# A change to a kernel

A Trainium2 kernel in raw Bass. Each change is traced through the code before it is run; then its result is given, and at the end why.

## The inputs

From the reference program:

~~~python
kernel_name = 'mk_decoder_preln_d4_seqx_r8_1fc3be'
~~~

The reference program's inputs, by name, type and shape:

~~~text
x: float32 [4, 256, 256]
ctx_1024: float32 [4, 256, 128]
fside_BxS2xS2_0: float32 [4, 256, 256]
fside_BxSx2_0: float32 [4, 256, 2]
L0_attn_norm_w: float32 [256]
L0_attn_in_proj_w: float32 [6448, 256]
L0_attn_conv_w: float32 [3072, 4]
L0_attn_conv_b: float32 [3072]
L0_attn_dt_bias: float32 [48]
L0_attn_A_log: float32 [48]
L0_attn_D_param: float32 [48]
L0_attn_inner_norm_w: float32 [3072]
L0_attn_out_proj_w: float32 [256, 3072]
L0_attn_conv_state: float32 [1, 3072, 3]
L0_attn_ssm_state: float32 [1, 48, 128, 64]
L0_xattn_Wq: float32 [128, 128]
L0_xattn_bq: float32 [128]
L0_xattn_Wk: float32 [128, 128]
L0_xattn_bk: float32 [128]
L0_ffn_gate_w: float32 [256, 64]
L0_ffn_gate_proj: float32 [64, 256, 96]
L0_ffn_up_proj: float32 [64, 256, 96]
L0_ffn_down_proj: float32 [64, 96, 256]
L1_attn_Wq: float32 [256, 256]
L1_attn_bq: float32 [256]
L1_attn_Wk: float32 [256, 256]
L1_attn_bk: float32 [256]
L1_attn_Wv: float32 [256, 256]
L1_attn_bv: float32 [256]
L1_attn_Wo: float32 [256, 256]
L1_attn_bo: float32 [256]
L1_xattn_in_proj_w: float32 [256, 128]
L1_xattn_conv_w: float32 [256, 4]
L1_xattn_conv_b: float32 [256]
L1_xattn_x_proj_w: float32 [40, 256]
L1_xattn_dt_proj_w: float32 [256, 8]
L1_xattn_dt_proj_b: float32 [256]
L1_xattn_A_log: float32 [256, 16]
L1_xattn_D: float32 [256]
L1_ffn_weight: float32 [256, 256]
L1_ffn_bias: float32 [256]
L2_attn_Wq: float32 [256, 256]
L2_attn_Wk: float32 [64, 256]
L2_attn_Wv: float32 [64, 256]
L2_attn_Wo: float32 [256, 256]
L2_ffn_w_r: float32 [256]
L2_ffn_b_r: float32 []
L2_ffn_w1: float32 [256, 1024]
L2_ffn_b1: float32 [1024]
L2_ffn_w2: float32 [1024, 256]
L2_ffn_b2: float32 [256]
L3_attn_W_in: float32 [8224, 256]
L3_attn_W_out: float32 [256, 2048]
L3_attn_gamma: float32 [2048]
L3_attn_beta: float32 [2048]
L3_attn_D: float32 [32, 64]
L3_xattn_Wq: float32 [256, 256]
L3_xattn_Wkv: float32 [128, 512]
L3_xattn_Wout: float32 [256, 256]
L3_xattn_bout: float32 [256]
L3_ffn_wg: float32 [256, 8]
L3_ffn_w1: float32 [8, 128, 256]
L3_ffn_w2: float32 [8, 256, 128]
~~~

## The kernel

This version passes the check below. Parts that the changes do not touch are left out, as marked.

~~~python
from contextlib import ExitStack
import numpy as np
import concourse.bass as bass
from concourse import mybir
F32 = mybir.dt.float32
BF16 = mybir.dt.bfloat16
ALU = mybir.AluOpType
ACT = mybir.ActivationFunctionType
AX = mybir.AxisListType.X
P = 128
B = 4
S = 256
D = 256
KT = D // P
ST = S // P
NT = B * ST
CTX = 128
LN_EPS = 1e-5
NEG = -1e30
EXP_LN = "natural_log_exp_and_others"
# ... lines 21 to 27 stand in the diff
SEM_START = 246
SEM_CHUNK = 252
class Programs:
    def __init__(self, nc):
        self.nc = nc
    def __enter__(self):
        return self
    def __exit__(self, *exc):
        return False
    def tensor(self, program):
        program(self.nc.tensor)
    def vector(self, program):
        program(self.nc.vector)
    def scalar(self, program):
        program(self.nc.scalar)
    def gpsimd(self, program):
        program(self.nc.gpsimd)
    def sync(self, program):
        program(self.nc.sync)
class Stage:
    passed = 0
    arrived = None
    cleared = None
    def __init__(self, nc, name, repeats=False):
        self.nc, self.name, self.stack, self.sems, self.repeats = nc, name, ExitStack(), [], repeats
# ... lines 53 to 56 left out
    def sem(self, *names):
        new = [self.nc.alloc_semaphore(f"{self.name}_{n}", num=self.base + len(self.sems) + i)
               for i, n in enumerate(names)]
        self.sems += new
        return new if len(new) > 1 else new[0]
    def sbuf(self, name, shape, dtype=F32):
        return self.stack.enter_context(self.nc.sbuf_tensor(f"{self.name}_{name}", shape, dtype))
    def psum(self, name, shape, dtype=F32):
        return self.stack.enter_context(self.nc.psum_tensor(f"{self.name}_{name}", shape, dtype))
# ... lines 66 to 68 left out
    def __exit__(self, *exc):
        if exc[0] is None:
            if self.repeats:
                self.nc.all_engine_barrier(sems_to_clear=range(self.base, self.base + len(self.sems)))
            elif self.opened:
                self.leave()
            for s in self.sems:
# ... lines 76 to 78 left out
    def leave(self):
        nc, arrived, cleared = self.nc, Stage.arrived, Stage.cleared
        for engine in (nc.tensor, nc.vector, nc.scalar, nc.sync):
            if Stage.passed:
                engine.wait_ge(cleared, Stage.passed)
# ... lines 84 to 88 left out
        if self.sems:
            nc.gpsimd.sem_clear(range(self.base, self.base + len(self.sems)))
        nc.gpsimd.sem_inc(cleared, 1)
# ... lines 92 to 104 left out
def normalize_rms(nc, g, loads, late, residual):
    res, xn, xT = g["res"], g["xn"], g["xT"]
    H = NT // 2
    with Stage(nc, f"ln{g['stage']}") as st:
# ... lines 109 to 118 left out
        with st.block() as block:
            @block.sync
            def _(sp):
                sp.dma_start(norm_w[:, :], g["in"]["norm_w"]).then_inc(loaded, 16)
                for to, of, sem in late[:2]:
# ... lines 124 to 126 left out
                for to, of, sem in late[2:]:
# ... lines 128 to 197 left out
def normalize(nc, g, loads=(), early=None, ones_in=(), mix=None, ahead=0, fill=(0, 0, 0)):
    res, xn, xT = g["res"], g["xn"], g["xT"]
    H = NT // 2
    stats, mv = g["stats"], g["mv"]
    with Stage(nc, f"ln{g['stage']}") as st:
# ... lines 203 to 212 left out
        with st.block() as block:
# ... lines 214 to 309 left out
            def _(act):
# ... lines 311 to 318 left out
                for h in range(2):
                    act.wait_ge(rstd, h + 1)
                    act.wait_ge(shifted, h + 1)
                    for t in (h * H + 2, h * H + 3):
                        nc.scalar.activation(xn[:, t, :], res[:, t, :], ACT.Identity, bias=shift[:, t:t + 1],
# ... lines 324 to 363 left out
def mamba2(nc, g):
    I = g["in"]
    with Stage(nc, "l0w") as wst:
# ... lines 367 to 372 left out
        w_sems = [nc.alloc_semaphore(f"l0_w{c}", num=SEM_CHUNK + c) for c in range(len(L0_CHUNKS))]
        late = [(w_in[:, :, 2 * L0_I:], I["l0_w_in"][:, :, 2 * L0_I:], w_sems[0])]
        last_in = []
        for c, js in enumerate(L0_CHUNKS):
            for c0 in (L0_I, 0):
                cols = slice(c0 + js[0] * P, c0 + (js[-1] + 1) * P)
                (late if c < 2 else last_in).append((w_in[:, :, cols], I["l0_w_in"][:, :, cols], w_sems[c]))
        normalize_rms(nc, g, [(heads[:, :], I["l0_heads"]), (chan[:, :, :], I["l0_chan"]),
                              (g["identb"][:, :], I["identb"]), (g["maskT"][:, :], I["maskT"]),
                              (g["mask"][:, :], I["mask"])],
                      late, residual)
        mamba2_stream(nc, g, w_in, w_out, h0, chan, heads, w_sems, last_in, residual)
def mamba2_stream(nc, g, w_in, w_out, h0, chan, heads, w_sems, last_in, residual):
    res, xT, xn, ident, maskT = g["res"], g["xT"], g["xn"], g["ident"], g["maskT"]
    I = g["in"]
# ... lines 388 to 391 left out
    CU, RC = 2, 3
# ... lines 393 to 420 left out
    for n in range(FIRST, END):
        for kind, there in (("unit", has(n - 2)), ("element", p_pe(n))):
# ... lines 423 to 431 left out
    with Stage(nc, "l0") as st:
# ... lines 433 to 459 left out
        py = st.psum("py", [P, 512])
# ... lines 461 to 486 left out
        with st.block() as block:
            @block.sync
            def _(sp):
                sp.dma_start(h0[:, :], I["l0_h0"]).then_inc(h0_in, 16)
                for b in range(B):
# ... lines 492 to 496 left out
                    for c in range(NC):
# ... lines 498 to 501 left out
                        units = slice(2 * CU * c, 2 * CU * (c + 1))
                        sp.dma_start(cumR[:, at % RC, :, :],
                                     g["l0_rows"][b % 2, 0, None, units, :].broadcast_to([P, 2 * CU, S])
                                     ).then_inc(rows_in[at % RC], 16)
                        for e in range(2):
                            heads2 = g["l0_rows"][b % 2, 1, units, :].rearrange("(c e) t -> e c t", e=2)[e]
# ... lines 508 to 523 left out
            def _(pe):
# ... lines 525 to 532 left out
                for n in range(FIRST, END):
# ... lines 534 to 543 left out
                    if has(u):
                        b, j = divmod(u, L0_J)
                        pt_free(pt_at["unit", n])
# ... lines 547 to 656 left out
            def _(act):
                nc.scalar.activation(neg_a[:, :], heads[:, 1:2], ACT.Exp).then_inc(neg_exp, 1)
                for n in range(FIRST, END):
# ... lines 660 to 665 left out
                    if has(n):
# ... lines 667 to 671 left out
                        nc.scalar.activation(acc[:, n % RA, :], px[:, n % 2, 0:S], ACT.Identity,
                                             bias=chan[:, n % L0_J, 4:5], scale=chan[:, n % L0_J, 3:4]
                                             ).then_inc(ident_done, 1)
                    u = n - 1
                    if has(u):
# ... lines 677 to 679 left out
                        nc.scalar.activation(sg[:, u % 2, :], th[:, :], ACT.Identity, bias=1.0).then_inc(sg_done, 1)
                    u = n - 2
                    if has(u):
                        act.wait_ge(pt_written, pt_at["unit", n] + 1)
# ... lines 684 to 695 left out
                        for e in range(2):
                            head = 2 * j + e
                            row = cumR[:, slot, 2 * (u % CU) + e, :]
                            last = nc.scalar.activation(dec[:, u % 2, e, 0:S], row, ACT.Relu,
                                                        bias=cum[:, b % 2, 0, head:head + 1])
# ... lines 701 to 727 left out
                    if i is not None:
# ... lines 729 to 731 left out
                        for k in range(2):
                            last = nc.scalar.activation(qk[:, i % 2, k, :], pp[:, k * S:(k + 1) * S], ACT.Identity,
                                                        bias=mix_b[:, k:k + 1])
                        last.then_inc(qk_done, 1)
                    i = mix_at(n, 1)
                    if i is not None:
# ... lines 738 to 740 left out
                        for k in range(KT):
                            nc.scalar.activation(att[:, i % 2, k, :], pE[:, i % 2, k * S:(k + 1) * S], ACT.Exp,
                                                 bias=fac[:, i % 2, 0, k:k + 1],
# ... lines 744 to 753 left out
                    if b is not None:
                        if 3 in ks:
                            if b >= 1:
                                act.wait_ge(cum_done, b)
                            nc.scalar.activation(dt[:, 0, :], pt[0:L0_H, S:2 * S], ACT.Identity,
                                                 bias=heads[:, 0:1]).then_inc(pt_read, 1)
# ... lines 760 to 785 left out
                    if (b is not None and 6 in ks) or (bn is not None and kn == 6):
                        if n > FIRST:
                            nc.scalar.preload_act_table_set(EXP_LN)
                        if b is not None:
                            act.wait_ge(dt_act, 3 * b + 2)
                            nc.scalar.activation(dt[:, 3, :], dt[:, 2, :], ACT.Ln, bias=1.0).then_inc(dt_act, 1)
# ... lines 792 to 856 left out
            def _(dve):
# ... lines 858 to 872 left out
                for n in range(FIRST, END):
# ... lines 874 to 915 left out
                    if has(v):
                        dve.wait_ge(hc_done, v + 1)
                        dve.wait_ge(xf_done, v + 1)
                        dve.wait_ge(pt_written, pt_at["unit", v + 2] + 1)
# ... lines 920 to 979 left out
def turn_over(nc, out, identb, maskT, n):
    for _ in range(n):
        nc.tensor.matmul(out, identb[:, :], maskT[:, None, :].broadcast_to([P, out.shape[1], P]), start=True, stop=True)
# ... lines 983 to 986 left out
def mixture(nc, g):
    res, xT, I = g["res"], g["xT"], g["in"]
    TOK = B * S
    with Stage(nc, "moe") as wst:
# ... lines 991 to 996 left out
        loads = [nc.alloc_semaphore(f"moe_loaded{r}", num=SEM_MOE + r) for r in range(MOE_RING)]
        normalize(nc, g, [(gate[:, :, :], I["moe_gate"])])
        with Stage(nc, "moee") as st:
            R, H, U, LAG, BEHIND = MOE_RING, 9, MOE_N, 3, 4
# ... lines 1001 to 1005 left out
            def pieces(e):
# ... lines 1007 to 1031 left out
            with st.block() as block:
# ... lines 1033 to 1058 left out
                def _(pe):
# ... lines 1060 to 1065 left out
                    for i in range(U + LAG):
                        if i < U:
                            pe.wait_ge(cast, i + 1)
                            for n, (ps, read, done) in enumerate(((pg, g_read, g_done), (pu, u_read, u_done))):
# ... lines 1070 to 1077 left out
                        if i >= LAG:
                            pe.wait_ge(h_done, i - LAG + 1)
                            for e in experts(i - LAG):
                                for q in range(4):
# ... lines 1082 to 1085 left out
                                    for t in range(2 * q, 2 * q + 2):
                                        parts = pieces(e)
                                        for n, (j, rows) in enumerate(parts):
                                            last = nc.tensor.matmul(
                                                po[:, t, :], hb[rows, j % H, t * P:(t + 1) * P], db[rows, j % H, :],
                                                start=(n == 0), stop=(n == len(parts) - 1))
# ... lines 1092 to 1195 left out
                            if j >= H:
                                dve.wait_ge(o_done, 4 * before(3 * ((j - H) // 3 + 1)))
                            nc.vector.tensor_tensor(hb[:, j % H, :], gb[:, j % 4, :], ub[:, j % 4, :],
                                                    ALU.mult).then_inc(h_done, 1)
                    for t in range(NT):
                        dve.wait_ge(rounded, t + 1)
                        nc.vector.tensor_tensor(res[:, t, :], res[:, t, :], accb[:, t, :], ALU.add)
TOK = B * S
HALF = TOK // 2
PIECES = 4
PAIRS = ((0, 0), (0, 1), (1, 0), (1, 1), (0, 2), (2, 0))
def head_parts(parts, H, HD):
    rows = min(P, H * HD)
    tiles = H * HD // rows
    flat = parts.rearrange("n w t -> n (w t)")[:, 0:H * HD * TOK]
    return flat.rearrange("n (b f w t) -> n b f w t", b=B, f=tiles, w=rows)
def load_rows(queue, stack, slot, parts, at, u, HD, done, part=slice(0, 1), of=1):
    n, f = stack.shape[2] // of, parts.shape[2] // of
    for c in range(len(PAIRS)):
        queue.dma_start(
# ... lines 1216 to 1223 stand in the diff
    heads, hd = vaug.shape[2], vaug.shape[3] - 1
    with Stage(nc, name) as st:
        qf = st.sbuf("qf", [P, 2, HALF])
        t1 = st.sbuf("t1", [P, HALF])
        rest = st.sbuf("rest", [P, HALF])
        parts = carried["pieces"]
        sent, first_in = carried["sent"], carried["first_in"]
        pm = st.psum("pm", [P, 2, 512])
        pw = st.psum("pw", [P, 2, 512])
        pv = st.psum("pv", [P, 2, 512])
        proj, taken, qf_done, split_done, v_chain, v_proj, v_done = st.sem(
            "proj", "taken", "qf_done", "split_done", "v_chain", "v_proj", "v_done")
        rotated, first_done = st.sem("rotated", "first_done")
        cleared, tables_in = st.sem("cleared", "tables_in")
        def srcs(src, k, cols):
            return src[:, k, cols] if src.shape[1] > 1 else src[:, 0, cols]
        with st.block() as block:
            @block.tensor
            def _(pe):
                for u in steps:
                    if u < len(units):
                        (w, ws, bias, tables, src, out), half = units[u]
                        cols = slice(half * HALF, (half + 1) * HALF)
                        if u >= 2:
                            pe.wait_ge(taken, u - 1)
                        for weight, ps in ((w, pm), (ws, pw)):
                            if weight is None:
                                continue
                            kts = weight.shape[1]
                            for k in range(kts):
                                last = nc.tensor.matmul(ps[0:weight.shape[2], u % 2, :], weight[:, k, :],
                                                        srcs(src, k, cols), start=(k == 0), stop=(k == kts - 1))
                        last.then_inc(proj, 1)
                    if u < NT:
                        if u >= 2:
                            pe.wait_ge(v_done, u - 1)
                        kts = vw.shape[1]
# ... lines 1261 to 1265 left out
            def _(act):
                slots = [(stack, n) for n in range(stacks[0].shape[1]) for stack in stacks]
                def clear(stack, n):
                    flat = stack[:, n, :, :].rearrange("p h t -> p (h t)").bitcast(F32)
                    nc.scalar.activation(flat, g["ones"][:, 0:1].broadcast_to([P, flat.shape[1]]), ACT.Copy,
                                         scale=0.0).then_inc(cleared, 1)
                clear(*slots[0])
                clear(*slots[1])
                for u in steps:
                    if u < len(units):
                        (w, ws, bias, tables, src, out), half = units[u]
                        width = w.shape[2]
                        if rotary:
                            act.wait_ge(rotated, u + 1)
                            if u >= PIECES:
                                act.wait_ge(sent[u % PIECES], 32 * (u // PIECES))
                            nc.scalar.copy(parts[0:width, u % PIECES, 0, :], qf[0:width, u % 2, :]).then_inc(first_done, 1)
                        else:
                            act.wait_ge(proj, u + 1)
                            if u >= 2:
                                act.wait_ge(split_done, u - 1)
                            nc.scalar.activation(qf[0:width, u % 2, :], pm[0:width, u % 2, :], ACT.Identity,
                                                 bias=0.0 if bias is None else bias).then_inc(taken, 1)
                    if u < NT and vb is None:
                        act.wait_ge(v_proj, u + 1)
                        nc.scalar.copy(vaug[:, u, :, 0:hd], pv[:, u % 2, 0:heads * hd].rearrange(
                            "p (h d) -> p h d", d=hd)).then_inc(v_done, 1)
                    if u + 2 < len(slots):
                        clear(*slots[u + 2])
            @block.gpsimd
            def _(pool):
                nc.gpsimd.memset(vaug[:, :, :, hd:hd + 1], 1.0)
# ... lines 1298 to 1309 stand in the diff
                def add_v(t):
                    dve.wait_ge(v_proj, t + 1)
                    nc.vector.tensor_tensor(
                        vaug[:, t, :, 0:hd], pv[:, t % 2, 0:heads * hd].rearrange("p (h d) -> p h d", d=hd),
                        vb.rearrange("p (h d) -> p h d", d=hd), ALU.add).then_inc(v_done, 1)
                if tables_of:
                    dve.wait_ge(tables_in, 16 * len(tables_of))
                def table(a, width, half):
                    if a.shape[1] == S:
                        return a[0:width, None, :].broadcast_to([width, HALF // S, S])
                    return a[0:width, half * HALF:(half + 1) * HALF].rearrange("p (b s) -> p b s", s=S)
                def by_s(a):
                    return a.rearrange("p (b s) -> p b s", s=S)
                def rotate(u):
                    (w, ws, bias, tables, src, out), half = units[u]
                    width = w.shape[2]
                    now = qf[0:width, u % 2, :]
                    dve.wait_ge(proj, u + 1)
                    if u >= 1:
                        dve.wait_ge(rotated, u)
                    link(nc.vector.tensor_tensor(by_s(t1[0:width, :]), by_s(pm[0:width, u % 2, :]),
                                                 table(tables[0], width, half), ALU.mult))
                    nc.vector.tensor_tensor(by_s(now), by_s(pw[0:width, u % 2, :]),
                                            table(tables[1], width, half), ALU.mult).then_inc(taken, 1)
                    dve.wait_ge(taken, u + 1)
                    nc.vector.tensor_tensor(now, now, t1[0:width, :], ALU.add).then_inc(rotated, 1)
                def split(u):
                    (w, ws, bias, tables, src, out), half = units[u]
                    width = w.shape[2]
                    now = qf[0:width, u % 2, :]
                    r, part = rest[0:width, :], [parts[0:width, u % PIECES, n, :] for n in range(3)]
# ... lines 1341 to 1344 left out
                    if u >= 1:
                        dve.wait_ge(split_done, u)
                    if u >= PIECES:
                        dve.wait_ge(sent[u % PIECES], 32 * (u // PIECES))
                    if not rotary:
                        nc.vector.tensor_copy(part[0], now).then_inc(first_done, 1)
                        dve.wait_ge(first_done, u + 1)
                    link(nc.vector.tensor_tensor(r, now, part[0], ALU.subtract))
                    link(nc.vector.tensor_copy(part[1], r))
                    nc.vector.tensor_tensor(part[2], r, part[1], ALU.subtract).then_inc(split_done, 1)
                for u in range(len(units) + rotary):
                    if rotary and u < len(units):
                        rotate(u)
                    if u >= rotary:
                        split(u - rotary)
                    if vb is not None and u < NT:
                        add_v(u)
                if vb is not None:
                    for t in range(len(units), NT):
                        add_v(t)
            @block.sync
# ... lines 1366 to 1383 stand in the diff
def attend(nc, g, name, H, HD, NKV, causal, scale, qparts, kparts, stacks, vaug, w_out, b_out, carried):
    res, ident, identb = g["res"], g["ident"], g["identb"]
    qs, ks = stacks
    RING = qs.shape[1]
    KR = 96
    REP = H // NKV
    NQ = H // 4
    XR = 8
    AR = 3
    N = B * H
    HH, W = H // 2, 2 * B
    LAG = HH + 13
    OUT_AT, TURN_AT, NORM_AT = 5, 8, 9
    MAX_AT, ROWS_AT, O_AT, PROJ_AT, ADD_AT = 1, 7, H + 8, H + 9, H + 10
    with Stage(nc, name) as st:
        vb = st.sbuf("vb", [P, 2, ST, NKV, 32])
        negm = st.sbuf("negm", [P, 2, ST, H])
        mT = st.sbuf("mT", [HH, 2, S])
        mrest = st.sbuf("mrest", [HH, 2, S])
        mparts = st.sbuf("mparts", [HH, 2, 3, S], BF16)
        ex = st.sbuf("ex", [P, XR, ST, S])
        quad = st.sbuf("quad", [P, 2, S])
        rden = st.sbuf("rden", [P, 2, ST, 4])
        o = st.sbuf("o", [P, 2, ST, H * HD])
# ... lines 1408 to 1414 left out
        q_in = st.sem(*[f"q_in{u}" for u in range(B)])
# ... lines 1416 to 1420 left out
        STEPS = range(LAG + N + ADD_AT - H + 1)
        def keys(t):
            return P if causal and t == 0 else S
        def quad_at(j, lag):
            q = (j - lag) // 4
            return q if (j - lag) % 4 == 0 and 0 <= q < B * NQ else None
        def batch_at(j, lag):
            u = (j - lag) // H
            return u if (j - lag) % H == 0 and 0 <= u < B else None
        def half_at(i, lag):
            w = (i - lag) // HH
            return w if (i - lag) % HH == 0 and 0 <= w < W else None
        def scores_of(at):
            u, n = at // H, at % H
            half, t, pair = n // HH, n % HH // (HH // 2), n % (HH // 2)
            return u, t, half * (HH // 2) + pair
        def added_by(w):
            return max(0, (HH * w + HH + MAX_AT - ADD_AT - LAG) // H + 1)
        def turned_by(u):
            return min(W - 1, (H * u + O_AT + LAG - HH - MAX_AT - 1) // HH)
# ... lines 1441 to 1453 stand in the diff
                    load_rows(sp, qs, 0, qparts, 0, RING, HD, q_in[RING], part=slice(half, half + 1), of=2)
            @block.gpsimd
            def _(pool):
                def values(u):
                    if u >= 2:
                        pool.wait_ge(used, (u - 1) * NQ)
                    nc.gpsimd.tensor_copy(vb[:, u % 2, :, :, 0:HD + 1], vaug[:, u * ST:(u + 1) * ST, :, :]
                                          ).then_inc(v_in, 1)
                def split_max(w):
                    now, rest, parts = mT[:, w % 2, :], mrest[:, w % 2, :], mparts[:, w % 2, :, :]
                    if w >= 2:
                        pool.wait_ge(m_rows[w - 2], 16 * 3)
                    pool.wait_ge(m_taken, w + 1)
                    nc.gpsimd.tensor_copy(parts[:, 0, :], now).then_inc(m_part, 1)
                    pool.wait_ge(m_part, 4 * w + 1)
                    nc.gpsimd.tensor_tensor(rest, now, parts[:, 0, :], ALU.subtract).then_inc(m_part, 1)
                    pool.wait_ge(m_part, 4 * w + 2)
                    nc.gpsimd.tensor_copy(parts[:, 1, :], rest).then_inc(m_part, 1)
                    pool.wait_ge(m_part, 4 * w + 3)
                    nc.gpsimd.tensor_tensor(rest, rest, parts[:, 1, :], ALU.subtract).then_inc(m_part, 1)
                    pool.wait_ge(m_part, 4 * w + 4)
                    nc.gpsimd.tensor_copy(parts[:, 2, :], rest).then_inc(m_split, 1)
                nc.gpsimd.memset(vb[:, :, :, :, HD + 1:], 0.0)
                for u in range(2):
                    values(u)
                for i in STEPS:
                    if half_at(i, HH + MAX_AT) is not None:
                        split_max(half_at(i, HH + MAX_AT))
                    u = batch_at(i - LAG, H + 2)
                    if u is not None and u + 2 < B:
                        values(u + 2)
            @block.tensor
            def _(pe):
# ... lines 1487 to 1493 stand in the diff
                    if at >= AR:
                        pe.wait_ge(maxed, at - AR + 1)
                    for e in range(2):
                        h = 2 * pair + e
                        last = nc.tensor.matmul(pA[:, at % AR, e, 0:keys(t)], qs[0:KR, u % RING, h, t * P:(t + 1) * P],
                                                ks[0:KR, u % RING, h // REP, 0:keys(t)], start=True, stop=not causal)
                        if causal:
                            last = nc.tensor.matmul(pA[:, at % AR, e, t * P:(t + 1) * P], identb[:, :],
                                                    g["mask"][:, :], start=False, stop=True)
                    last.then_inc(scored, 1)
                def shifted_scores(at):
                    u, h = at // H, at % H
                    if h % HH == 0:
                        pe.wait_ge(m_rows[at // HH], 16 * 3)
                    if at >= 2:
                        pe.wait_ge(exp_done, at - 1)
                    for k in range(ST):
                        q0 = P if causal and k == 1 else 0
                        last = nc.tensor.matmul(pS[:, at % 2, k, q0:S], ks[:, u % RING, h // REP, k * P:(k + 1) * P],
                                                qs[:, u % RING, h, q0:S], start=True, stop=not causal)
# ... lines 1514 to 1560 left out
                                                    w_out[:, k, :], start=(k == 0), stop=(k == KT - 1))
                    last.then_inc(outp, 1)
                for i in range(AR - 1):
                    first_scores(i)
                for i in STEPS:
                    j = i - LAG
                    if 0 <= j < N:
                        shifted_scores(j)
                    if i + AR - 1 < N:
                        first_scores(i + AR - 1)
                    if quad_at(j, OUT_AT) is not None:
                        outputs(quad_at(j, OUT_AT))
                    if quad_at(j, TURN_AT) is not None:
                        turn_quad(quad_at(j, TURN_AT))
                    if half_at(i, HH + MAX_AT) is not None:
                        turn_max(half_at(i, HH + MAX_AT))
                    if batch_at(j, O_AT) is not None:
                        turn_o(batch_at(j, O_AT))
                    if batch_at(j, PROJ_AT) is not None:
                        project(batch_at(j, PROJ_AT))
                if name == "l3xa":
# ... lines 1582 to 1587 stand in the diff
                        act.wait_ge(scored2, at + 1)
                        if at >= XR and at % 4 == 0:
                            act.wait_ge(used, (at - XR) // 4 + 1)
                        if causal:
                            nc.scalar.activation(ex[:, at % XR, 0, :], pS[:, at % 2, 0, :], ACT.Exp, scale=scale)
                            nc.scalar.activation(ex[:, at % XR, 1, P:S], pS[:, at % 2, 1, P:S], ACT.Exp,
                                                 scale=scale).then_inc(exp_done, 1)
                        else:
                            nc.scalar.activation(ex[:, at % XR, :, :], pS[:, at % 2, :, :], ACT.Exp,
                                                 scale=scale).then_inc(exp_done, 1)
                    q = quad_at(at, OUT_AT + 1)
                    if q is not None:
                        act.wait_ge(used, q + 1)
                        if q >= 2:
                            act.wait_ge(quad_turned, q - 1)
                        nc.scalar.copy(quad[:, q % 2, :], pV[:, q % 2, :]).then_inc(quad_copied, 1)
                    w = half_at(i, HH + ROWS_AT)
                    if w is not None:
                        u, heads = w // 2, slice(w % 2 * HH, (w % 2 + 1) * HH)
                        act.wait_ge(m_split, w + 1)
                        for n in range(3):
                            act.dma_start(qs[KR + n:KR + n + 1, u % RING, heads, :], mparts[:, w % 2, n, :]
# ... lines 1610 to 1618 left out
            def _(dve):
# ... lines 1620 to 1625 left out
                def normalized(at):
# ... lines 1627 to 1629 left out
                    link(nc.vector.reciprocal(rden[:, at % 2, :, :], heads[:, :, :, HD]))
                    for t in range(ST):
                        last = nc.vector.tensor_tensor(
                            o[:, u % 2, t, 4 * q * HD:4 * (q + 1) * HD].rearrange("p (h d) -> p h d", h=4),
                            heads[:, t, :, 0:HD], rden[:, at % 2, t, :, None].broadcast_to([P, 4, HD]), ALU.mult)
# ... lines 1635 to 1659 left out
                    if batch_at(j, ADD_AT) is not None:
                        residual(batch_at(j, ADD_AT))
                    for step in range(ST + 1):
                        u = batch_at(j, ADD_AT + 2 + step)
                        if u is not None and u < B - 1:
                            if step < ST:
                                dve.wait_ge(added, u + 1)
                                nc.vector.bn_stats(g["stats"][:, ST * u + step, :], res[:, ST * u + step, :]
                                                   ).then_inc(measured, 1)
                            else:
                                dve.wait_ge(measured, ST * (u + 1))
                                for t in range(ST * u, ST * (u + 1)):
                                    nc.vector.bn_aggr(g["mv"][:, t, :], g["stats"][:, t, :])
def causal_attention(nc, g):
    I, xT = g["in"], g["xT"]
    H, HD = 16, 16
    src = xT[:, :, :, :].rearrange("p k b s -> p k (b s)")
    with Stage(nc, "l1") as st:
        w = st.sbuf("w", [P, KT, 4, D])
        bias = st.sbuf("bias", [P, 2, KT])
        rows = st.sbuf("rows", [P, 2, D])
# ... lines 1681 to 1687 stand in the diff
        project_heads(nc, g, "l1p", items, (w[:, :, 2, :], rows[:, 0, :], src, vaug), stacks, *parts, HD, carried)
        attend(nc, g, "l1a", H, HD, H, True, HD ** -0.5, parts[0], parts[1], stacks, vaug, w[:, :, 3, :], rows[:, 1, :],
               carried)
def rotary_attention(nc, g):
    I, xT = g["in"], g["xT"]
    H, HD, NKV = 32, 8, 8
    KD = NKV * HD
    src = xT[:, :, :, :].rearrange("p k b s -> p k (b s)")
    with Stage(nc, "l2") as st:
        w = st.sbuf("w", [P, KT, 3 * D + 3 * KD])
        rope = st.sbuf("rope", [P, 2, 2, S])
# ... lines 1699 to 1705 stand in the diff
                  (rope[:, 0, 0, :], rope[:, 0, 1, :]), src, parts[0][:, :, f, :, :]) for f in range(KT)]
        items.append((w[:, :, k0:k0 + KD], w[:, :, k0 + KD:k0 + 2 * KD], None, (rope[:, 1, 0, :], rope[:, 1, 1, :]), src,
                      parts[1][:, :, 0, :, :]))
        project_heads(nc, g, "l2p", items, (w[:, :, k0 + 2 * KD:k0 + 3 * KD], None, src, vaug), stacks, *parts, HD, carried)
        attend(nc, g, "l2a", H, HD, NKV, False, HD ** -0.5, parts[0], parts[1], stacks, vaug, w[:, :, 2 * D:3 * D], None,
               carried)
def positional_cross(nc, g):
    I, xT = g["in"], g["xT"]
    H, HD = 32, 8
    src = xT[:, :, :, :].rearrange("p k b s -> p k (b s)")
    csrc = g["ctxT"][:, :, :].rearrange("p (k b) s -> p k (b s)", k=1)
    with Stage(nc, "l3x") as st:
        w = st.sbuf("w", [P, KT, 3, D])
        wk = st.sbuf("wk", [P, 1, 3, D])
        rows = st.sbuf("rows", [P, D])
        vaug = st.sbuf("vaug", [P, NT, H, HD + 1])
# ... lines 1722 to 1728 stand in the diff
            tables = (rope[:, 0, :], rope[:, 1, :])
            items = [(w[:, :, 0, f * P:(f + 1) * P], w[:, :, 1, f * P:(f + 1) * P], None, tables, src,
                      parts[0][:, :, f, :, :]) for f in range(KT)]
            items += [(wk[:, :, 0, f * P:(f + 1) * P], wk[:, :, 1, f * P:(f + 1) * P], None, tables, csrc,
                       parts[1][:, :, f, :, :]) for f in range(KT)]
            project_heads(nc, g, "l3xp", items, (wk[:, :, 2, :], None, csrc, vaug), stacks, *parts, HD, carried,
                          [(rope[:, n, :], g["rope"][:, n, :]) for n in range(2)])
        attend(nc, g, "l3xa", H, HD, H, False, HD ** -0.5, parts[0], parts[1], stacks, vaug, w[:, :, 2, :], rows[:, :],
               carried)
TWO_PI = 6.283185307179586
PI_A = 6.28125
PI_B = float(np.float32(np.round((TWO_PI - PI_A) * 2 ** 21) / 2 ** 21))
PI_C = float(np.float32(TWO_PI - PI_A - PI_B))
ROUND = 12582912.0
def axial_angles(nc, dve, link, rope, ang, turns, meta, pos_in, angle):
    limit = float(np.float32(3.1415925))
    dve.wait_ge(pos_in, 32)
    link(nc.vector.tensor_scalar(ang[:, :], ang[:, :], meta[:, 0:1], None, ALU.mult))
    for n, ahead in enumerate((TWO_PI / 4, 0.0)):
        out = rope[:, n, :]
# ... lines 1749 to 1760 left out
def mamba1(nc, g):
    res, xT, I = g["res"], g["xT"], g["in"]
    with Stage(nc, "m1w") as wst:
# ... lines 1764 to 1777 left out
        with Stage(nc, "m1a") as st:
# ... lines 1779 to 1787 left out
            (proj, zeroed, raw_done, conv_done, v_chain, gate_sig, sig_done, u_done, xd_proj, xd_done, dt_proj, a_chain,
             soft_done, sent, exp_done, q_done, q_turned) = st.sem(
                "proj", "zeroed", "raw_done", "conv_done", "v_chain", "gate_sig", "sig_done", "u_done", "xd_proj",
                "xd_done", "dt_proj", "a_chain", "soft_done", "sent", "exp_done", "q_done", "q_turned")
            def tokens(half):
                return slice(half * HALF, (half + 1) * HALF)
            def batches(half):
                return slice(half * B // 2, (half + 1) * B // 2)
            with st.block() as block:
# ... lines 1797 to 1825 left out
                def _(act):
# ... lines 1827 to 1840 left out
                    for half in range(2):
                        act.wait_ge(xd_proj, half + 1)
                        nc.scalar.copy(xd[:, tokens(half)], pd[0:M1_R + 2 * M1_N, half, :]).then_inc(xd_done, 1)
                        for n in range(M1_ET):
                            i = M1_ET * half + n
                            act.wait_ge(dt_proj, i + 1)
                            nc.scalar.activation(soft[:, 0, n, tokens(half)], px[:, n, half, :],
                                                 ACT.Identity, bias=chan[:, n, 5:6]).then_inc(a_chain, 1)
# ... lines 1849 to 1855 left out
                            nc.scalar.activation(soft[:, 3, n, tokens(half)], soft[:, 2, n, tokens(half)], ACT.Ln,
                                                 bias=1.0).then_inc(soft_done, 1)
# ... lines 1858 to 1916 left out
                def _(sp):
                    for half in range(2):
                        sp.wait_ge(xd_done, half + 1)
                        sp.dma_start(g["bc_rows"][:, tokens(half)], xd[M1_R:, tokens(half)]).then_inc(sent, 16)
                    sp.wait_ge(sent, 32)
        with Stage(nc, "m1b") as st:
            CH, NCH, R, RD, RH = M1_CH, M1_N // M1_CH, 4, 2, 4
# ... lines 1924 to 1935 left out
            units = [(b, c, n) for b in range(B) for c in range(NCH) for n in range(M1_ET)]
            C0 = M1_R + M1_N
            PAIRS_OF = len(units) // M1_ET
            with st.block() as block:
# ... lines 1940 to 1949 left out
                def _(act):
                    act.wait_ge(zeroed, 1)
                    for i, (b, c, n) in enumerate(units):
# ... lines 1953 to 1959 left out
                def _(pool):
                    for i, (b, c, n) in enumerate(units):
# ... lines 1962 to 2008 left out
                def _(pe):
# ... lines 2010 to 2019 left out
                    def turn(i):
                        b, c, n = units[i]
# ... lines 2022 to 2047 left out
def ternary(nc, g):
    res, xT, I = g["res"], g["xT"], g["in"]
    with Stage(nc, "l1fw") as wst:
        bias = wst.sbuf("bias", [P, D])
        normalize(nc, g, [(bias[:, :], I["l1f_b"])])
        with Stage(nc, "l1f") as st:
            po = st.psum("po", [P, 4, 512])
            v_chain, outp, added, summed = st.sem("v_chain", "outp", "added", "summed")
            with st.block() as block:
# ... lines 2057 to 2070 left out
                def _(pool):
                    for t in range(NT):
                        nc.gpsimd.tensor_tensor(res[:, t, :], res[:, t, :], bias[:, :], ALU.add).then_inc(added, 1)
# ... lines 2074 to 2096 left out
    before = w_out[:, 0, 0:D] if j == 1 else sums[:, 0, :]
    link(nc.vector.tensor_tensor(sums[:, 0, :], before, row, ALU.add))
def half_tokens(nc, g, ahead):
    res, xT, I = g["res"], g["xT"], g["in"]
    with Stage(nc, "l2fw") as wst:
# ... lines 2102 to 2107 left out
        before = wst.sbuf("before", [P, ST, S])
        normalize(nc, g, [(w_r[:, :, :], I["l2f_wr"]), (b_r[:, :], I["l2f_br"]), (before[:, :, :], I["before"]),
                          (w1[:, :, :], I["l2f_w1"]), (b1[:, :], I["l2f_b1"])], ahead=4, fill=FILL)
        with Stage(nc, "l2f") as st:
# ... lines 2112 to 2127 left out
            (scored, score_done, sent, row_in, v_chain, up, h_done, down, taken, out_chain, turned, score_row) = st.sem(
                "scored", "score_done", "sent", "row_in", "v_chain", "up", "h_done", "down",
                "taken", "out_chain", "turned", "score_row")
            pos_in, angle, sine, tables_out, second_in = st.sem("pos_in", "angle", "sine", "tables_out", "second_in")
            with st.block() as block:
                @block.sync
                def _(sp):
# ... lines 2135 to 2139 left out
                    sp.dma_start(g["score_row"].rearrange("a (t p) -> (a t) p", p=P), by_tile[:, :]).then_inc(sent, 16)
                    sp.wait_ge(sent, 16)
# ... lines 2142 to 2179 left out
                def _(act):
                    for u in range(2 * MOD_FT):
                        f, half = u // 2, u % 2
                        act.wait_ge(up, u + 1)
                        nc.scalar.activation(hT[:, f, half * HALF:(half + 1) * HALF], ph[:, u % 4, :],
                                             ACT.Gelu_apprx_tanh, bias=b1[:, f:f + 1]).then_inc(h_done, 1)
# ... lines 2186 to 2227 left out
def top_experts(nc, g):
    res, xT, I = g["res"], g["xT"], g["in"]
    with Stage(nc, "l3fw") as wst:
# ... lines 2231 to 2236 left out
        with Stage(nc, "l3f") as st:
# ... lines 2238 to 2250 left out
            with st.block() as block:
# ... lines 2252 to 2286 left out
                def _(act):
                    act.wait_ge(shifted, 1)
                    nc.scalar.activation(gs[:, :, :], gs[:, :, :], ACT.Exp).then_inc(exp_done, 1)
                    for e in range(TOP_E):
                        for half in range(2):
# ... lines 2292 to 2294 left out
                            nc.scalar.activation(hT[:, e % 2, half * HALF:(half + 1) * HALF], ph[:, half, :],
# ... lines 2296 to 2335 left out
def quant_experts(nc, g):
    res, xT, I, ctxT = g["res"], g["xT"], g["in"], g["ctxT"]
    ident, identb, ones = g["ident"], g["identb"], g["ones"]
    LAST = 2 * B - 1
    with Stage(nc, "l2xw") as wst:
        wgu = wst.sbuf("wgu", [P, KT, B, S])
        normalize(nc, g, [(wgu[:, :, :, :], I["l2x_gu"])], ahead=6)
        with Stage(nc, "l2x") as st:
# ... lines 2344 to 2384 left out
            with st.block() as block:
# ... lines 2386 to 2473 left out
                def _(act):
# ... lines 2475 to 2487 left out
                    def integers(u):
                        act.wait_ge(clamped, u + 1)
                        nc.scalar.activation(q[:, u, :, 0:cols(u)], rnd[:, u, :, 0:cols(u)], ACT.Identity,
                                             bias=unround[:, 0:1]).then_inc(q_done, 1)
# ... lines 2492 to 2495 left out
                    def sigmoid(u):
# ... lines 2497 to 2500 left out
                        nc.scalar.activation(sig[:, u, :, :], sig[:, u, :, :], ACT.Ln,
                                             bias=ones[:, 0:1]).then_inc(soft_done, 1)
# ... lines 2503 to 2676 left out
def half_tokens_then_mamba3(nc, g):
    with Stage(nc, "l3w") as wst:
# ... lines 2679 to 2683 left out
        w_in_in = nc.alloc_semaphore("l3_w_in_in", num=SEM_EARLY)
        out_in = nc.alloc_semaphore("l3_out_in", num=SEM_LATE)
# ... lines 2686 to 2701 left out
def load_decay_rows(queue, m, rows, c, done):
    heads = slice(2 * L3_CU * c, 2 * L3_CU * (c + 1))
    queue.dma_start(m["cumR"][:, c % L3_RC, :, :], rows[None, heads, :].broadcast_to([P, 2 * L3_CU, S])).then_inc(done, 16)
def mamba3_element(nc, g, name, m, end, start):
# ... lines 2706 to 2714 left out
    with Stage(nc, name, repeats=heads and start is not None) as st:
# ... lines 2716 to 2727 left out
        pbc, pz, pc, py, ptr = banks[:, 0, :], banks[:, 1, :], banks[:, 2:4, :], banks[:, 4, :], banks[:, 5, :]
# ... lines 2729 to 2744 left out
        with st.block() as block:
# ... lines 2746 to 2777 left out
            def _(pe):
                def pair(j):
                    if j >= 1:
                        pe.wait_ge(bc_done, j)
                    for n, c0 in enumerate((BC, CC)):
# ... lines 2783 to 2873 left out
            def _(act):
                def decays(j):
# ... lines 2876 to 2878 left out
                    for e in range(2):
                        row = cumR[:, j // L3_CU % L3_RC, 2 * (j % L3_CU) + e, :]
                        last = nc.scalar.activation(dec[:, j % 2, e, P:S], row[:, P:S], ACT.Exp,
                                                    bias=cumN[:, 0, 2 * j + e:2 * j + e + 1])
# ... lines 2883 to 3023 left out
def lay_out(inputs):
    bf16 = mybir.dt.np(BF16)
    v = {k: np.asarray(a) for k, a in inputs.items()}
    def tiles(a):
        return np.ascontiguousarray(a.reshape(-1, P, *a.shape[1:]).swapaxes(0, 1))
# ... lines 3029 to 3032 left out
        at = np.arange(heads * hd).reshape(heads // n, n, hd)
# ... lines 3034 to 3115 left out
def build(nc, I, out):
# ... lines 3117 to 3119 left out
    Stage.arrived = nc.alloc_semaphore("arrived", num=SEM_ARRIVED)
    Stage.cleared = nc.alloc_semaphore("cleared", num=SEM_ARRIVED + 1)
    def sbuf(name, shape, dtype=F32):
        return ctx.enter_context(nc.sbuf_tensor(name, shape, dtype))
    with ctx:
# ... lines 3125 to 3128 left out
        g["rope"] = nc.dram_tensor("rope_tables", (P, 2, TOK), F32, kind="Internal").ap()
        g["parts"] = [nc.dram_tensor(f"parts_{n}", (3, D, B * S), BF16, kind="Internal").ap() for n in "qk"]
# ... lines 3131 to 3140 left out
        g["x_in"] = [nc.alloc_semaphore(f"x_in{h}", num=SEM_START + h) for h in range(2)]
        g["ident_in"] = nc.alloc_semaphore("ident_in", num=SEM_START + 2)
# ... lines 3143 to 3177 left out
def kernel(**inputs):
# ... lines 3179 to 3182 left out
    I = {name: nc.dram_tensor(f"in_{name}", a.shape, mybir.dt.from_np(a.dtype), kind="ExternalInput").ap()
         for name, a in arrays.items()}
    out = nc.dram_tensor("out", (B, S, D), F32, kind="ExternalOutput").ap()
    build(nc, I, out)
    result = run_bass_kernel_spmd(nc, [{f"in_{n}": a for n, a in arrays.items()}], core_ids=[0])
    return result.results[0]["out"]
~~~

## The check

Each version is built for the chip and then run in the instruction-level simulator with its race detector on. The run must end, and the outputs must be finite and agree with the reference within bounds. A version can fail by a data race, a semaphore race, a deadlock, NaN or inf, wrong values, a read of memory that it has not written, or a refusal by the build. The simulator fills memory that was never written with NaN and refuses most reads of bytes that still belong to an earlier tile.

## Change 1, to the kernel above

~~~diff
--- before.py
+++ after.py
@@ -21,7 +21,7 @@
 SIGMOID = "sigmoid_and_others"
 EXP_TANH = "exp_and_others"
 SEM_BASE = (106, 162)
-SEM_ARRIVED = 215
+SEM_ARRIVED = 218
 SEM_EARLY, SEM_LATE = 250, 251
 SEM_CARRIED = 200
 SEM_MOE = 240
@@ -1216,8 +1216,15 @@
             stack[c:6 * HD:len(PAIRS), slot, part.start * n:part.stop * n, :].rearrange("d (f h) t -> d f (h t)", f=f),
             parts[PAIRS[c][at], u, part.start * f:part.stop * f, :, :].rearrange("f (d h) t -> d f (h t)", d=HD)
         ).then_inc(done, 16)
+def send_pieces(queue, carried, u, unit):
+    (w, ws, bias, tables, src, out), half = unit
+    for e in range(2):
+        queue.dma_start(out[:, 2 * half + e, :, :].rearrange("n w t -> w n t"),
+                        carried["pieces"][0:w.shape[2], u % PIECES, :, e * S:(e + 1) * S]
+                        ).then_inc(carried["sent"][u % PIECES], 16)
 def project_heads(nc, g, name, items, v, stacks, qparts, kparts, HD, carried, tables_of=()):
     units = [(item, half) for half in range(2) for item in items]
+    carried["units"] = units
     steps = range(max(len(units), NT))
     rotary = items[0][3] is not None
     vw, vb, vsrc, vaug = v
@@ -1298,12 +1305,9 @@
                 pool.wait_ge(cleared, 2)
                 pool.dma_start(stacks[1][96:99, 0, :, :], g["in"]["ones_rows2"][:, 0:stacks[1].shape[2], :]
                                ).then_inc(first_in, 16)
-                for n in range(PIECES):
-                    sends = len(range(n, len(items), PIECES))
-                    if sends:
-                        pool.wait_ge(sent[n], 32 * sends)
+                for n in range(KT):
+                    pool.wait_ge(sent[n], 32)
                 load_rows(pool, stacks[0], 0, qparts, 0, 0, HD, first_in)
-                load_rows(pool, stacks[1], 0, kparts, 1, 0, HD, first_in)
             @block.vector
             def _(dve):
                 link = in_order(dve, v_chain)
@@ -1366,18 +1370,18 @@
             def _(sp):
                 for to, of in tables_of:
                     sp.dma_start(to, of).then_inc(tables_in, 16)
-                for u, ((w, ws, bias, tables, src, out), half) in enumerate(units):
-                    width = w.shape[2]
+                for u in range(len(items)):
                     sp.wait_ge(split_done, u + 1)
-                    for e in range(2):
-                        sp.dma_start(out[:, 2 * half + e, :, :].rearrange("n w t -> w n t"),
-                                     parts[0:width, u % PIECES, :, e * S:(e + 1) * S]
-                                     ).then_inc(sent[u % PIECES], 16)
-def carry(nc, st, name, at, units):
-    sems = [nc.alloc_semaphore(f"{name}_{n}", num=SEM_CARRIED + (PIECES + 1) * at + i)
-            for i, n in enumerate(("sent0", "sent1", "sent2", "sent3", "first_in"))]
+                    send_pieces(sp, carried, u, units[u])
+                sp.wait_ge(cleared, 2)
+                for n in range(KT, len(items)):
+                    sp.wait_ge(sent[n], 32)
+                load_rows(sp, stacks[1], 0, kparts, 1, 0, HD, carried["first_k"])
+def carry(nc, st, name, at):
+    sems = [nc.alloc_semaphore(f"{name}_{n}", num=SEM_CARRIED + (PIECES + 2) * at + i)
+            for i, n in enumerate(("sent0", "sent1", "sent2", "sent3", "first_in", "first_k"))]
     return {"pieces": st.sbuf("pieces", [P, PIECES, 3, HALF], BF16), "sent": sems[:PIECES], "first_in": sems[PIECES],
-            "units": units}
+            "first_k": sems[PIECES + 1]}
 def head_stacks(st, H, NKV):
     ring = B if H + NKV <= 40 else 3
     return st.sbuf("qs", [P, ring, H, S], BF16), st.sbuf("ks", [P, ring, NKV, S], BF16)
@@ -1441,13 +1445,17 @@
         with st.block() as block:
             @block.sync
             def _(sp):
+                units = carried["units"]
                 for u in range(1, RING):
                     if u == 2:
+                        for late in range(len(units) // 2, len(units)):
+                            send_pieces(sp, carried, late, units[late])
                         for n in range(PIECES):
-                            sp.wait_ge(carried["sent"][n], 32 * len(range(n, carried["units"], PIECES)))
+                            sp.wait_ge(carried["sent"][n], 32 * len(range(n, len(units), PIECES)))
                     load_rows(sp, ks, u, kparts, 1, u, HD, k_in[u])
-                    load_rows(sp, qs, u, qparts, 0, u, HD, q_in[u])
                     sp.dma_start(ks[KR:KR + 3, u, :, :], g["in"]["ones_rows2"][:, 0:NKV, :]).then_inc(k_in[u], 16)
+                    if u >= 2:
+                        load_rows(sp, qs, u, qparts, 0, u, HD, q_in[u])
                 for half in range(2 if RING < B else 0):
                     sp.wait_ge(used, (half + 1) * NQ // 2)
                     load_rows(sp, ks, 0, kparts, 1, RING, HD, k_in[RING], part=slice(half, half + 1), of=2)
@@ -1487,7 +1495,8 @@
                 def first_scores(at):
                     u, t, pair = scores_of(at)
                     if at == 0:
-                        pe.wait_ge(carried["first_in"], 16 * 13)
+                        pe.wait_ge(carried["first_in"], 16 * 7)
+                        pe.wait_ge(carried["first_k"], 16 * 6)
                     if at % H == 0 and u >= 1:
                         pe.wait_ge(q_in[u], 16 * (6 if u < RING else 12))
                         pe.wait_ge(k_in[u], 16 * (7 if u < RING else 12))
@@ -1582,6 +1591,7 @@
                     turn_over(nc, pX[:, :].rearrange("p (n c) -> p n c", c=P), identb, g["maskT"], FILL[0])
             @block.scalar
             def _(act):
+                load_rows(act, qs, 1, qparts, 0, 1, HD, q_in[1])
                 for i in STEPS:
                     at = i - LAG
                     if 0 <= at < N:
@@ -1681,7 +1691,7 @@
         vaug = st.sbuf("vaug", [P, NT, H, HD + 1])
         normalize(nc, g, [(w[:, :, :, :], I["l1_w"]), (bias[:, :, :], I["l1_b"]), (rows[:, :, :], I["l1_rows"])])
         stacks = head_stacks(st, H, H)
-        carried = carry(nc, st, "l1", 0, 8)
+        carried = carry(nc, st, "l1", 0)
         parts = [head_parts(g["parts"][n], H, HD) for n in range(2)]
         items = [(w[:, :, n, f * P:(f + 1) * P], None, bias[:, n, f:f + 1], None, src, parts[n][:, :, f, :, :])
                  for n in range(2) for f in range(KT)]
@@ -1699,7 +1709,7 @@
         vaug = st.sbuf("vaug", [P, NT, NKV, HD + 1])
         normalize(nc, g, [(w[:, :, :], I["l2_w"]), (rope[:, :, :, :], I["l2_rope"])], ahead=6)
         stacks = head_stacks(st, H, NKV)
-        carried = carry(nc, st, "l2", 1, 6)
+        carried = carry(nc, st, "l2", 1)
         parts = [head_parts(g["parts"][0], H, HD), head_parts(g["parts"][1], NKV, HD)]
         k0 = 3 * D
         items = [(w[:, :, f * P:(f + 1) * P], w[:, :, D + f * P:D + (f + 1) * P], None,
@@ -1722,7 +1732,7 @@
         normalize(nc, g, [(w[:, :, :, :], I["l3x_w"]), (wk[:, :, :, :], I["l3x_wk"]), (rows[:, :], I["l3x_row"])],
                   ahead=6)
         stacks = head_stacks(st, H, H)
-        carried = carry(nc, st, "l3x", 2, 8)
+        carried = carry(nc, st, "l3x", 2)
         parts = [head_parts(g["parts"][n], H, HD) for n in range(2)]
         with Stage(nc, "l3xr") as rt:
             rope = rt.sbuf("rope", [P, 2, TOK])
~~~

### Trace

1. The diff, hunk by hunk.
 - `SEM_ARRIVED` goes 215 → 218.
 - New `send_pieces`: two DMAs per unit from `carried["pieces"]` to `out`, each adding 16 to `sent[u % PIECES]`. `carried["units"]` becomes the list of units.
 - Pool waits `sent[0]` and `sent[1]` at 32, then loads only `stacks[0]`.
 - SP sends only the first `len(items)` units, waits `cleared` and the key `sent`s, then loads `stacks[1]` slot 0 into `first_k`.
 - `carry` takes six semaphores per layer and drops `units`.
 - SP in `attend` loads key slot 1, sends the late units at u == 2, waits for all of `sent`, and loads queries only from u = 2.
 - PE waits `first_in` 16*7 and `first_k` 16*6.
 - ACT loads `qs` slot 1 into `q_in[1]`.
 - Three `carry` calls lose an argument.

2. Semaphore numbers. `SEM_CARRIED + (PIECES + 2) * at + i` gives 200..205, 206..211 and 212..217 for at = 0, 1, 2. `arrived` and `cleared` become 218 and 219. The next printed constant is 240, so no printed numbers collide.

3. Counts on the first batch. Pool's ones-row DMA adds 16 to `first_in`, and `load_rows` issues `len(PAIRS)` = 6 DMAs, so the total is 16*7. SP's six key DMAs give `first_k` 16*6. The old 13 was 1 + 6 + 6, and the split agrees. The two waits in `first_scores(0)` are exact totals.

4. Which units belong to half 0? `units = [(item, half) for half in range(2) for item in items]`. In l1 and l3x there are 4 items: units 0 and 1 are q, 2 and 3 are k, and 4..7 repeat them for half 1. In l2 there are 3 items: 0 and 1 are q, 2 is k, 3..5 are half 1. Pool's `range(KT)` waits on `sent[0]`, `sent[1]`, so both q units of half 0 have landed. SP's `range(KT, len(items))` waits on `sent[2]`, `sent[3]` (l1, l3x) or `sent[2]` (l2), so the keys have landed. Two DMAs give 32 each. By the Trainium skill page on DMA, only the full count means that the data has landed; these waits use full counts.

5. Can the ring `pieces` stall now that late units are not sent in the projection stage? Units u >= 4 wait `sent[u % PIECES] >= 32 * (u // PIECES)`, which is 32. In l1, units 4..7 need units 0..3 sent, and SP sends exactly those. In l2, units 4 and 5 need units 0 and 1; unit 3 takes slot 3 for the first time. No late unit needs another late unit's send, so DVE and ACT reach the end without SP's late sends.

6. Late sends and the removed wait. The old loop had `sp.wait_ge(split_done, u + 1)` for every unit; the new one has it only for half 0. In `attend`, SP issues `send_pieces(sp, carried, late, units[late])` with no wait on DVE's splits. Does the stage boundary order them? `leave` is partly left out (lines 84 to 88). The printed lines show each engine but Pool waiting `cleared` for the passes before, then the omitted lines, then Pool's clear and `sem_inc(cleared, 1)`. If the omitted lines only increment `arrived`, with Pool alone waiting on it, SP could run into `attend` early and read pieces not yet split.

7. What else in the passing code bears on that boundary? The projection holds `pm`, `pw` and `pv`, each `[P, 2, 512]` fp32: 2 banks each, 6 of 8. `attend` has `pA` with AR = 3 slots of 2*256 fp32, 3 banks, so it cannot fit in the two banks that are left and must overlap one of those six. PE's `first_scores(0)` waits only on the first loads, which depend on half-0 units, before and after the change. In l1, PE has no printed wait for DVE's last `add_v` reads of `pv` or ACT's last reads of `pm`. Slots 0 to 2 of `pA` are written before any `maxed` wait. This would be an unordered PSUM reuse unless the boundary holds PE for DVE and ACT.

8. So the passing version needs a boundary at which all engines have arrived before the next stage works. The separate names `arrived` and `cleared` fit that: the next stage uses the other base while Pool clears. The evidence is inference, since the deciding lines are left out. With such a boundary, all late splits of DVE and copies of ACT precede SP's late sends.

9. `sent` increments under that boundary. Before arriving, DVE's `split(4)` and `split(5)` waited `sent[0]` and `sent[1]` at 32, and in l1 and l3x `split(6)` and `split(7)` did so for the other two. Hence late increments to 64 start from a full 32. Pool's own waits at 32 are met by the first sends alone. At u == 2, SP waits the totals: 64 on each in l1; 64, 64, 32, 32 in l2. These equal the sends, and SP itself issues them before waiting.

10. ACT's new loads of `qs` slot 1. Source: batch 1 of `qparts`, half 0, from units 0 and 1. In l2 and l3x ACT itself waits `sent[0]` and `sent[1]` at u = 4, 5. In l1 ACT at u = 7 waits `split_done` 6, which follows `split(5)` and DVE's two `sent` waits. Destination: `slots[2]` is cleared by ACT at u = 0; later `taken` or `first_done` increments follow that clear on ACT's FIFO, and DVE waits come back to ACT through `split_done` in l1; in the rotary layers the return is the `sent` wait, met after SP's `split_done`. Both source and destination are ordered even without step 8.

11. Key slot 1 by SP: it is `slots[3]`, cleared at ACT's u = 1. The boundary covers it. `kparts` batch 1 is half 0, already waited for. `q_in[1]` gets six from ACT and none from SP, because of `if u >= 2`; `k_in[1]` gets 6 + 1. PE waits 16*6 and 16*7 for u = 1, which match.

12. DRAM overlap. Late sends write `out[:, 2 * half + e]` = batches 2 and 3, while slots 0 and 1 read batches 0 and 1. SP reads batches 2 and 3 only after the total `sent` waits. The next layer's writes come after PE has waited for those loads.

13. Lifetimes and legality. `pieces` is allocated in the outer stage of each layer (`st`, not `rt`, in l3x), so it is live in `attend`. The DMAs are plain bf16 copies from SP, ACT and Pool, no cast, which the Trainium skill page on DMA allows on these queues. Pool's ones rows 96:99 do not meet SP's rows below 96. Names `stacks`, `kparts`, `cleared` and `sent` exist in the closure.

14. Weighing. Every count agrees. The riskiest access is SP's late read of `pieces`, with no printed wait on `split_done`; it rests on the stage boundary, which the `pA` reuse implies is real. If it were not, the first failure would be a data race on `pieces`, with mixed counts on `sent` second. The forecast is a pass, with that reservation.

Verdict before the run: it passes the check (chance of passing: 68 in 100).

### Result

The version passed the check. It also gave the right result on a Trainium2 chip.

## Why change 1 passed

A near version failed with a semaphore race:

~~~text
SemaphoreRace: SP (I-14309) increments semaphore 204:l1_first_in from 112 to 128 and is not ordered after Pool (I-14322)'s wait for it >= 112, which can be met by Pool (I-14194) (incremented it to 16), Pool (I-14197) (incremented it to 32), Pool (I-14198) (incremented it to 48), Pool (I-14199) (incremented it to 64), Pool (I-14200) (incremented it to 80), Pool (I-14201) (incremented it to 96), Pool (I-14202) (incremented it to 112) and also by Pool (I-14197) (incremented it to 32), Pool (I-14198) (incremented it to 48), Pool (I-14199) (incremented it to 64), Pool (I-14200) (incremented it to 80), Pool (I-14201) (incremented it to 96), Pool (I-14202) (incremented it to 112) and this update: o [cut]
~~~

From that version to this one:

~~~diff
--- before.py
+++ after.py
@@ -22,5 +22,5 @@
 EXP_TANH = "exp_and_others"
 SEM_BASE = (106, 162)
-SEM_ARRIVED = 215
+SEM_ARRIVED = 218
 SEM_EARLY, SEM_LATE = 250, 251
 SEM_CARRIED = 200
@@ -1377,9 +1377,10 @@
                 for n in range(KT, len(items)):
                     sp.wait_ge(sent[n], 32)
-                load_rows(sp, stacks[1], 0, kparts, 1, 0, HD, first_in)
+                load_rows(sp, stacks[1], 0, kparts, 1, 0, HD, carried["first_k"])
 def carry(nc, st, name, at):
-    sems = [nc.alloc_semaphore(f"{name}_{n}", num=SEM_CARRIED + (PIECES + 1) * at + i)
-            for i, n in enumerate(("sent0", "sent1", "sent2", "sent3", "first_in"))]
-    return {"pieces": st.sbuf("pieces", [P, PIECES, 3, HALF], BF16), "sent": sems[:PIECES], "first_in": sems[PIECES]}
+    sems = [nc.alloc_semaphore(f"{name}_{n}", num=SEM_CARRIED + (PIECES + 2) * at + i)
+            for i, n in enumerate(("sent0", "sent1", "sent2", "sent3", "first_in", "first_k"))]
+    return {"pieces": st.sbuf("pieces", [P, PIECES, 3, HALF], BF16), "sent": sems[:PIECES], "first_in": sems[PIECES],
+            "first_k": sems[PIECES + 1]}
 def head_stacks(st, H, NKV):
     ring = B if H + NKV <= 40 else 3
@@ -1495,5 +1496,6 @@
                     u, t, pair = scores_of(at)
                     if at == 0:
-                        pe.wait_ge(carried["first_in"], 16 * 13)
+                        pe.wait_ge(carried["first_in"], 16 * 7)
+                        pe.wait_ge(carried["first_k"], 16 * 6)
                     if at % H == 0 and u >= 1:
                         pe.wait_ge(q_in[u], 16 * (6 if u < RING else 12))
~~~

The rule comes from the message: a threshold wait must not be reachable through a different increment that is ordered neither after the wait nor after the increments that the wait counted. The Trainium skill's DMA page supports it: with two DMAs in flight on one semaphore, one's early increments can fill the other's count.

The split of the first loads is where the near version broke. Pool issues the ones-row DMA and six query loads, 16 * 7 = 112. SP issues the key loads. In the near version SP used `first_in` as well. The message shows a Pool wait for 112 that all seven Pool increments meet, or that Pool (I-14197) to Pool (I-14202) meet with SP (I-14309) in place of Pool (I-14194), likely the ones-row DMA. That Pool wait is not among the printed lines.

Here `load_rows(sp, stacks[1], 0, kparts, 1, 0, HD, carried["first_k"])` keeps SP off `first_in`. Only Pool's 112 reach `first_in` and only SP's 96 reach `first_k`, and PE waits for both totals. Six names per layer fill 200 to 217, so `SEM_ARRIVED = 218` makes room. The original kernel also had 13 on `first_in`, but Pool issued them all, so no second queue could complete the count.

Whether the near version harms a chip: not run.

The trace in hindsight. The forecast was right. Step 3 touched the deciding point by counting 7 and 6 DMAs as exact totals, but named no second waiter on `first_in` and no reason why an unordered increment from a second queue matters. Step 14 instead called SP's late read of `pieces` riskiest.

Step 10 names a destination chain that the printed lines do not show. That chain needs DVE to wait for ACT's `taken` or `first_done` in `split`; the printed `first_done` wait stands only under `if not rotary` and follows DVE's own increment. Its conclusion, "Both source and destination are ordered even without step 8", still holds, through PE. In l1 `pe.wait_ge(taken, u - 1)` follows ACT's later `taken`, and ACT waits for the `proj` that comes after it. In the rotary layers `pe.wait_ge(v_done, u - 1)` follows ACT's later `v_done`, and the return is `proj`, DVE's `rotated` and ACT's wait for it.

Steps 6 to 9 and 11 rest on the stage boundary, partly left out. The checker's pass settles the doubt about the late sends for the simulator. The separate chip run gave the right result.

To carry over. When a change moves some DMAs of one semaphore to another issuing queue, check every wait on that semaphore for a mix of both queues' increments that meets it early, not only the final total.
